# A change to a kernel

A Trainium2 kernel in raw Bass. Each change is traced through the code before it is run; then its result is given, and at the end why.

## The inputs

From the reference program:

~~~python
kernel_name = 'mk_xattn_seq_d1_seqx_r2_d9de99'
~~~

The reference program's inputs, by name, type and shape:

~~~text
x: float32 [16, 512, 1024]
ctx_2048: float32 [16, 512, 1024]
L0_xattn_theta_w: float32 [256, 512]
L0_xattn_theta_b: float32 [256]
L0_xattn_phi_w: float32 [256, 512]
L0_xattn_phi_b: float32 [256]
L0_xattn_g_w: float32 [256, 512]
L0_xattn_g_b: float32 [256]
L0_xattn_w_w: float32 [512, 256]
L0_xattn_w_b: float32 [512]
L0_xattn_bn_gamma: float32 [512]
L0_xattn_bn_beta: float32 [512]
L0_xattn_bn_mean: float32 [512]
L0_xattn_bn_var: float32 [512]
~~~

## The kernel

This version passes the check below. Lines that stand in the diff are not repeated here, as marked.

~~~python
from contextlib import ExitStack
import concourse.bass as bass
from concourse import mybir
F32 = mybir.dt.float32
F32R = mybir.dt.float32r
BF16 = mybir.dt.bfloat16
ALU = mybir.AluOpType
ACT = mybir.ActivationFunctionType
P = 128
EPS = 1e-5
def xattn_kernel(nc, x, ctx_in, theta_w, theta_b, phi_w, phi_b, g_w, g_b, w_w, w_b,
                 bn_gamma, bn_beta, bn_mean, bn_var, out):
    B, C, N = x.shape
    CI = theta_w.shape[0]
    KC = C // P
    KI = CI // P
    HALF = 512
    NH = N // HALF
    CH = N // P
    QT = 4
# ... lines 21 to 42 stand in the diff
        def sem(name):
            return ctx.enter_context(nc.semaphore(name))
        x_sb = [sb(f"x_sb{p}", [P, KC, N]) for p in range(2)]
        ctx_sb = sb("ctx_sb", [P, NK, QN])
        ctxT = sb("ctxT", [P, RING, C])
        ctxT_hi = sb("ctxT_hi", [P, CH, C], F32R)
        ctxT_lo = sb("ctxT_lo", [P, CH, C], F32R)
        x_hi = sb("x_hi", [P, KC, N], F32R)
        x_lo = sb("x_lo", [P, KC, N], F32R)
        th_hi = sb("th_hi", [P, KI, N], F32R)
        th_lo = sb("th_lo", [P, KI, N], F32R)
        gram_hi = sb("gram_hi", [P, UPPER], F32R)
        gram_lo = sb("gram_lo", [P, UPPER], F32R)
# ... lines 56 to 63 stand in the diff
        wt_lo = sb("wt_lo", [P, KC, CI], F32R)
        wp_hi = sb("wp_hi", [P, KC, CI], F32R)
        wp_lo = sb("wp_lo", [P, KC, CI], F32R)
        z_hi = sb("z_hi", [P, KC, C], F32R)
        z_lo = sb("z_lo", [P, KC, C], F32R)
        phi_nat = sb("phi_nat", [P, KI, C])
        zb_row = sb("zb_row", [P, C])
        bp_row = sb("bp_row", [P, CI])
        ctx_sum = sb("ctx_sum", [P, C])
# ... lines 73 to 78 stand in the diff
        p1_raw = sb("p1_raw", [P, KI])
        p1 = sb("p1", [P, KI])
        vec_rows = sb("vec_rows", [5 * KC + 3 * KI, P])
        vec_cols = sb("vec_cols", [P, 5 * KC + 3 * KI])
        bt_col, bp_col, bg_col = (vec_cols[:, 5 * KC + i * KI:5 * KC + (i + 1) * KI] for i in range(3))
        nbp_col = sb("nbp_col", [P, KI])
# ... lines 85 to 90 stand in the diff
        wsT = x_sb[1][:, 3, :].rearrange("p (k o) -> p k o", k=KI)
        theta_nat = stage[:, 0:KI * C].rearrange("p (k c) -> p k c", k=KI)
# ... lines 93 to 106 stand in the diff
        wide_done = sem("wide_done")
        zb_done, zb_taken = sem("zb_done"), sem("zb_taken")
        split_hi = sem("split_hi")
        ctxT_made = sem("ctxT_made")
        ctxT_hi_made = sem("ctxT_hi_made")
        ctxT_lo_made = sem("ctxT_lo_made")
        ctxT_used = sem("ctxT_used")
        sum_split = sem("sum_split")
# ... lines 115 to 136 stand in the diff
                body(2 * t, t, 0, True, True)
                body(2 * t + 1, t, 1, True, True)
            body(B - 2, B // 2 - 1, 0, True, False)
            body(B - 1, B // 2 - 1, 1, False, False)
        block = ctx.enter_context(nc.Block())
        @block.sync
        def _(sp):
            def load_ctx(b):
                src = ctx_in[b].rearrange("(k q) (a n) -> a q k n", q=32, a=QT)
                for a in range(QT):
                    sp.dma_start(ctx_sb[32 * a:32 * a + 32, :, :], src[a]).then_inc(in_ctx, 16)
            def load_x(b, par):
                sp.dma_start(x_sb[par][:, :, :], x[b].rearrange("(m p) n -> p m n", p=P)).then_inc(in_x[par], 16)
            sp.dma_start(w_nat, w_w.rearrange("(m p) c -> p m c", p=P)).then_inc(in_w1, 16)
            row = 0
            for v in (w_b, bn_gamma, bn_beta, bn_mean, bn_var, theta_b, phi_b, g_b):
                rows = v.shape[0] // P
                sp.dma_start(vec_rows[row:row + rows, :], v.rearrange("(m p) -> m p", p=P)).then_inc(in_vec, 16)
                row += rows
            sp.dma_start(g_nat, g_w.rearrange("(k p) c -> p k c", p=P)).then_inc(in_w2, 16)
            load_ctx(0)
            sp.dma_start(phi_nat[:, :, :], phi_w.rearrange("(k p) c -> p k c", p=P)).then_inc(in_w3, 16)
            sp.dma_start(theta_nat, theta_w.rearrange("(k p) c -> p k c", p=P)).then_inc(in_w4, 16)
            sp.dma_start(bp_row[:, :], phi_b.partition_broadcast(P)).then_inc(in_bp, 16)
            load_x(0, 0)
            sp.wait_ge(ctxT_made, CH)
            load_ctx(1)
            sp.wait_ge(work_done, SETUP_GROUPS - 4)
            sp.wait_ge(zb_done, 1)
            load_x(1, 1)
            def body(b, half, par, nxt, nxt2):
                if nxt2:
# ... lines 169 to 175 stand in the diff
                    load_x(b + 2, par)
            batches(sp, body)
            sp.wait_ge(stored, 16 * KC * B)
        @block.gpsimd
        def _(pool):
            nc.gpsimd.memset(ident[:, :], 0.0).then_inc(ident_done, 1)
            pool.wait_ge(ident_done, 1)
            nc.gpsimd.affine_select(out=ident[:, :], in_=ident[:, :], compare_op=ALU.not_equal, fill=1.0, base=0,
                                    pattern=[[-1, P]], channel_multiplier=1).then_inc(ident_done, 1)
            nc.gpsimd.memset(ones_r[:, :].bitcast(F32), 1.0).then_inc(ones_done, 1)
            def prep_ctx(b, first=False):
                for c in range(CH):
                    src = ctxT[:, c % RING, :]
                    if first:
                        pool.wait_ge(ctxT_made, c + 1)
                    else:
                        if c == 0:
                            pool.wait_ge(sum_split, 2 * b)
                        pool.wait_ge(ctxT_hi_made, CH * b + (c + 1))
                        nc.gpsimd.tensor_tensor(ctxT_lo[:, c, :], src, f(ctxT_hi[:, c, :]),
                                                ALU.subtract).then_inc(ctxT_lo_made, 1)
                    if c == 0:
                        nc.gpsimd.tensor_copy(ctx_sum[:, :], src).then_inc(ctxT_used, 1)
                    else:
                        pool.wait_ge(ctxT_used, CH * b + c)
                        if c == CH - 1:
                            nc.gpsimd.tensor_tensor(sum_hi[:, :], ctx_sum[:, :], src, ALU.add).then_inc(sum_split, 1)
                        nc.gpsimd.tensor_tensor(ctx_sum[:, :], ctx_sum[:, :], src, ALU.add).then_inc(ctxT_used, 1)
                pool.wait_ge(ctxT_used, CH * b + CH)
                pool.wait_ge(sum_split, 2 * b + 1)
                nc.gpsimd.tensor_tensor(sum_lo[:, :], ctx_sum[:, :], f(sum_hi[:, :]), ALU.subtract).then_inc(sum_split, 1)
            def prep_x(b, par):
                for k in range(KC):
                    pool.wait_ge(x_hi_made, KC * b + (k + 1))
                    nc.gpsimd.tensor_tensor(x_lo[:, k, :], x_sb[par][:, k, :], f(x_hi[:, k, :]),
                                            ALU.subtract).then_inc(x_lo_made, 1)
            prep_ctx(0, first=True)
            prep_x(0, 0)
            def body(b, half, par, nxt, nxt2):
                if nxt:
                    prep_ctx(b + 1)
                    prep_x(b + 1, 1 - par)
            batches(pool, body)
        @block.scalar
        def _(act):
            def hi(dst, src, sem_):
                nc.scalar.activation(dst, src, ACT.Copy).then_inc(sem_, 1)
            def ctx_hi(b, c):
                act.wait_ge(ctxT_made, CH * b + (c + 1))
                hi(ctxT_hi[:, c, :], ctxT[:, c % RING, :], ctxT_hi_made)
            def prep_x(b, half, par):
# ... lines 227 to 232 stand in the diff
                ctx_hi(0, c)
            for g in range(KC):
                act.wait_ge(work_done, 3 + g)
                hi(z_hi[:, g, :], wbank[(2 + g) % NW][:, :], split_hi)
            for g, dst in ((6, wp_hi[:, 0:2, :]), (7, wp_hi[:, 2:4, :]), (8, wt_hi[:, 0:2, :]), (9, wt_hi[:, 2:4, :])):
                act.wait_ge(work_done, g + 1)
# ... lines 239 to 267 stand in the diff
                theta(1)
                if nxt:
                    prep_x(b + 1, half + (1 if par else 0), 1 - par)
            batches(act, body)
        @block.vector
        def _(dve):
            steps = [0]
            def chain(ins):
                steps[0] += 1
                ins.then_inc(vec_step, 1)
                dve.wait_ge(vec_step, steps[0])
            def transpose_chunk(b, c, free):
                if free:
                    dve.wait_ge(ctxT_used, CH * b + (c + 1 - RING))
                nc.vector.transpose(ctxT[:, c % RING, :].rearrange("p (k q) -> p k q", q=32),
                                    ctx_sb[:, :, 32 * c:32 * c + 32]).then_inc(ctxT_made, 1)
            dve.wait_ge(vec_turned, 1)
            chain(nc.vector.tensor_copy(vec_cols[:, :], gbank[1][:, 0:5 * KC + 3 * KI]))
            wb_, gamma_, beta_, mean_, var_ = (vec_cols[:, i * KC:(i + 1) * KC] for i in range(5))
            ve, root, r0, r2, r3, r4, wm = (tmp[:, i, :] for i in range(7))
            chain(nc.vector.tensor_scalar(ve, var_, EPS, None, ALU.add))
            dve.wait_ge(root_done, 1)
            chain(nc.vector.reciprocal(r0, root))
            chain(nc.vector.tensor_tensor(r2, r0, r0, ALU.mult))
            chain(nc.vector.tensor_tensor(r3, r2, ve, ALU.mult))
            chain(nc.vector.tensor_scalar(r4, r3, -0.5, 1.5, ALU.mult, ALU.add))
            chain(nc.vector.tensor_tensor(r2, r0, r4, ALU.mult))
            chain(nc.vector.tensor_tensor(scale[:, :], r2, gamma_, ALU.mult))
            chain(nc.vector.tensor_tensor(wm, wb_, mean_, ALU.subtract))
            chain(nc.vector.tensor_tensor(r3, wm, scale[:, :], ALU.mult))
            chain(nc.vector.tensor_tensor(const[:, :], r3, beta_, ALU.add))
            nc.vector.tensor_scalar(nbp_col[:, :], bp_col[:, :], float(N), None, ALU.mult).then_inc(wide_done, 1)
            dve.wait_ge(in_w1, 16)
            for m in range(KC):
                nc.vector.tensor_scalar(ws_nat[:, m, :], w_nat[:, m, :], scale[:, m:m + 1], 1.0 / N,
                                        ALU.mult, ALU.mult).then_inc(wide_done, 1)
            dve.wait_ge(ones_done, 1)
            for k in range(KI):
                nc.vector.tensor_scalar(bg_wide[:, k, :], f(ones_r[:, :]), bg_col[:, k:k + 1], None,
                                        ALU.mult).then_inc(wide_done, 1)
            for k in range(KI):
                dve.wait_ge(work_done, k + 1)
                nc.vector.tensor_copy(wsT[:, k, :], wbank[k][:, :]).then_inc(work_free, 1)
            dve.wait_ge(in_ctx, 16 * QT)
            def first_lo(c):
                dve.wait_ge(ctxT_hi_made, c + 1)
                nc.vector.tensor_tensor(ctxT_lo[:, c, :], ctxT[:, c % RING, :], f(ctxT_hi[:, c, :]),
                                        ALU.subtract).then_inc(ctxT_lo_made, 1)
            for c in range(CH):
                transpose_chunk(0, c, c >= RING)
                if c > 0:
                    first_lo(c - 1)
            first_lo(CH - 1)
            for g in range(KC):
                dve.wait_ge(split_hi, g + 1)
                nc.vector.tensor_tensor(z_lo[:, g, :], wbank[(2 + g) % NW][:, :], f(z_hi[:, g, :]),
                                        ALU.subtract).then_inc(work_free, 1)
            dve.wait_ge(zb_done, 1)
            nc.vector.tensor_copy(zb_row[:, :], gbank[0][:, :]).then_inc(zb_taken, 1)
            for g, dh, dl in ((6, wp_hi[:, 0:2, :], wp_lo[:, 0:2, :]), (7, wp_hi[:, 2:4, :], wp_lo[:, 2:4, :]),
                              (8, wt_hi[:, 0:2, :], wt_lo[:, 0:2, :]), (9, wt_hi[:, 2:4, :], wt_lo[:, 2:4, :])):
                dve.wait_ge(split_hi, g - 1)
                nc.vector.tensor_tensor(dl, wbank[g % NW][:, :].rearrange("p (k c) -> p k c", k=2), f(dh),
                                        ALU.subtract).then_inc(work_free, 1)
            dve.wait_ge(in_bp, 16)
# ... lines 333 to 376 stand in the diff
                    nc.vector.tensor_tensor(t_lo[:, m, :], stage[:, r * CI:(r + 1) * CI], f(t_hi[:, m, :]),
                                            ALU.subtract).then_inc(t_lo_made, 1)
                for r, m in enumerate(T_ORDER):
                    dve.wait_ge(t_done, KC * b + (r + 1))
                    nc.vector.scalar_tensor_tensor(out=stage[:, r * CI:(r + 1) * CI], in0=bp_row[:, :],
                                                   scalar=s_col[:, m:m + 1],
                                                   in1=gbank[T_BANK[r]][:, 0:CI],
                                                   op0=ALU.mult, op1=ALU.add).then_inc(t_taken, 1)
# ... lines 385 to 395 stand in the diff
                                                   scalar=p1[:, k:k + 1], in1=gbank[Q_BANK[k]][:, :],
                                                   op0=ALU.mult, op1=ALU.add).then_inc(q_taken, 1)
                    if k > 0:
                        q_lo_part(k - 1)
                q_lo_part(KI - 1)
# ... lines 401 to 410 stand in the diff
        @block.tensor
        def _(pe):
            def mm(dst, lhsT, rhs, start, stop):
                return nc.tensor.matmul(dst, lhsT, rhs, start=start, stop=stop, skip_group_check=True)
            def setup():
                pe.wait_ge(ident_done, 2)
                pe.wait_ge(in_vec, 16 * 8)
                rows = 5 * KC + 3 * KI
                nc.tensor.transpose(gbank[1][:, 0:rows], vec_rows[:, :], ident[0:rows, 0:rows]).then_inc(vec_turned, 1)
                pe.wait_ge(wide_done, 1 + KC)
                for k in range(KI):
                    for m in range(KC):
                        ins = nc.tensor.transpose(wbank[k][:, m * P:(m + 1) * P], ws_nat[:, m, k * P:(k + 1) * P],
                                                  ident[:, :])
                    ins.then_inc(work_done, 1)
                pe.wait_ge(in_w2, 16)
                pe.wait_ge(work_free, KI)
                for j in range(KC):
                    for k in range(KI):
                        ins = nc.tensor.matmul(wbank[(2 + j) % NW][:, :], g_nat[:, k, j * P:(j + 1) * P], wsT[:, k, :],
                                               start=k == 0, stop=k == KI - 1)
                    ins.then_inc(work_done, 1)
                pe.wait_ge(wide_done, 1 + KC + KI)
                for k in range(KI):
                    ins = nc.tensor.matmul(gbank[0][:, :], bg_wide[:, k, :], wsT[:, k, :], start=k == 0,
                                           stop=k == KI - 1)
                ins.then_inc(zb_done, 1)
                for name, nat, first in ((in_w3, phi_nat, 6), (in_w4, theta_nat, 8)):
                    pe.wait_ge(name, 16)
                    for g in range(2):
                        pe.wait_ge(work_free, first + g - NW + 1)
                        for j in range(2):
                            for k in range(KI):
                                c = 2 * g + j
                                ins = nc.tensor.transpose(
                                    wbank[(first + g) % NW][:, j * CI + k * P:j * CI + (k + 1) * P],
                                    nat[:, k, c * P:(c + 1) * P], ident[:, :])
# ... lines 448 to 490 stand in the diff
                    for j in range(KC):
                        g_h, g_l = gram_block(gram_hi, low_hi, j, m), gram_block(gram_lo, low_lo, j, m)
                        mm(dst, g_h, wp_hi[:, j, :], j == 0, False)
                        mm(dst, g_h, wp_lo[:, j, :], False, False)
                        ins = mm(dst, g_l, wp_hi[:, j, :], False, j == KC - 1)
                    ins.then_inc(t_done, 1)
# ... lines 497 to 514 stand in the diff
                pe.wait_ge(t_taken, KC * b + 3)
                for r, j in enumerate(T_ORDER):
                    pe.wait_ge(t_lo_made, KC * b + (r + 1))
                    for k in range(KI):
                        dst = gbank[Q_BANK[k]][:, :]
                        t_h, t_l = t_hi[:, j, k * P:(k + 1) * P], t_lo[:, j, k * P:(k + 1) * P]
                        mm(dst, t_h, z_hi[:, j, :], r == 0, False)
                        mm(dst, t_h, z_lo[:, j, :], False, False)
                        ins = mm(dst, t_l, z_hi[:, j, :], False, r == KC - 1)
                        if r == KC - 1:
# ... lines 525 to 549 stand in the diff
_INS = ['x', 'ctx_2048', 'L0_xattn_theta_w', 'L0_xattn_theta_b', 'L0_xattn_phi_w', 'L0_xattn_phi_b',
        'L0_xattn_g_w', 'L0_xattn_g_b', 'L0_xattn_w_w', 'L0_xattn_w_b', 'L0_xattn_bn_gamma',
        'L0_xattn_bn_beta', 'L0_xattn_bn_mean', 'L0_xattn_bn_var']
_OUT = ((16, 512, 1024), 'float32')
def kernel(**inputs):
    import numpy as _np
    import concourse.bacc as _bacc
    from concourse import mybir as _mybir
    from concourse.bass_utils import run_bass_kernel_spmd as _run
    nc = _bacc.Bacc("TRN2", target_bir_lowering=False, num_devices=1, dynamic_dma_scratch_size=1024)
    arrays, args = {}, []
    for name in _INS:
        a = _np.ascontiguousarray(inputs[name])
        arrays[f"in_{name}_dram"] = a
        args.append(nc.dram_tensor(f"in_{name}_dram", a.shape, _mybir.dt.from_np(a.dtype), kind="ExternalInput").ap())
    shape, dtype = _OUT
    args.append(nc.dram_tensor("out_0_dram", shape, _mybir.dt.from_np(_np.dtype(dtype)), kind="ExternalOutput").ap())
    xattn_kernel(nc, *args)
    r = _run(nc, [arrays], core_ids=[0])
    return r.results[0]["out_0_dram"]
~~~

## The check

Each version is built for the chip and then run in the instruction-level simulator with its race detector on. The run must end, and the outputs must be finite and agree with the reference within bounds. A version can fail by a data race, a semaphore race, a deadlock, NaN or inf, wrong values, a read of memory that it has not written, or a refusal by the build. The simulator fills memory that was never written with NaN and refuses most reads of bytes that still belong to an earlier tile. The race detector takes semaphore waits and drains, with what follows from them, as order. Queue order serves between TensorE's matmuls and transposes, except in the row-tile case below; on another engine it does not order a compute instruction's write after an earlier compute instruction's read, whatever the distance. It also counts as data races, when nothing orders them, two engines on one PSUM bank and 32-partition quadrant, reads included; two matmuls from different row tiles of one tiling mode into one bank and quadrant; and two Pool instructions in which different Q7 cores both read or both write the same 16 partitions, the cores being counted from each operand's start partition. A wait on an engine's compute instruction covers its earlier compute instructions. Most reads of SBUF or PSUM bytes last written under another tensor's name are refused, padding included.

## Change 1, to the kernel above

~~~diff
--- before.py
+++ after.py
@@ -21,22 +21,22 @@
     QN = N // QT
     NK = C // 32
     RING = 4
-    EARLY = 6
     assert CH * 32 == QN and NH * HALF == N
-    ROW0 = [sum((KC - r) * P for r in range(i)) for i in range(KC)]
-    UPPER = ROW0[-1] + P
-    BANK_OF_ROW = [0, 1, 2, 2]
-    BANK_SPAN = [(ROW0[0], ROW0[1]), (ROW0[1], ROW0[2]), (ROW0[2], UPPER)]
-    LOWER = [(3, 2), (2, 1), (3, 1), (1, 0), (2, 0), (3, 0)]
+    HELD = [(0, 0), (0, 1), (0, 2), (1, 1), (1, 2), (1, 3), (2, 2), (2, 3), (3, 0), (3, 3)]
+    UPPER = len(HELD) * P
+    BANK_SPAN = [(0, 3 * P), (3 * P, 6 * P), (6 * P, UPPER)]
+    LOWER = [(3, 2), (0, 3), (1, 0), (2, 1), (3, 1), (2, 0)]
+    TURNED_EARLY = [(0, 0, 0), (1, 1, 0), (2, 2, 0), (3, 1, 1), (4, 2, 1), (6, 2, 2), (8, 0, 3)]
+    TURNED_LATE = [(5, 3, 1), (7, 3, 2), (9, 3, 3)]
+    LAST_OF_BANK = (2, 5, 9)
+    PLAIN = [(0, 3, 0), (3, 6, 5), (6, 9, 10), (9, 10, 15)]
     T_BANK = [0, 1, 2, 0]
     Q_BANK = [1, 2]
-    T_ORDER = [3, 2, 1, 0]
+    T_ORDER = [2, 3, 1, 0]
     NW = 5
     SETUP_GROUPS = 10
-    G_S, G_LOW, G_TH, G_OUT = 0, 1, 3, 7
-    GROUPS = G_OUT + KC * NH
-    def seq(b, pos):
-        return b * GROUPS + (SETUP_GROUPS + pos)
+    NO = KC * NH
+    NT = KI * NH
     with ExitStack() as ctx:
         def sb(name, shape, dt=F32):
             return ctx.enter_context(nc.sbuf_tensor(name, shape, dt))
@@ -56,8 +56,7 @@
         low_hi = sb("low_hi", [P, len(LOWER), P], F32R)
         low_lo = sb("low_lo", [P, len(LOWER), P], F32R)
         stage = sb("stage", [P, UPPER])
-        t_hi = sb("t_hi", [P, KC, CI], F32R)
-        t_lo = sb("t_lo", [P, KC, CI], F32R)
+        mt = sb("mt", [P, KC, C], F32R)
         q_hi = sb("q_hi", [P, KI, C], F32R)
         q_lo = sb("q_lo", [P, KI, C], F32R)
         wt_hi = sb("wt_hi", [P, KC, CI], F32R)
@@ -73,6 +72,7 @@
         sum_hi = sb("sum_hi", [P, C], F32R)
         sum_lo = sb("sum_lo", [P, C], F32R)
         ident = sb("ident", [P, P])
+        ident_r = sb("ident_r", [P, P], F32R)
         ones_r = sb("ones_r", [P, P], F32R)
         junk = sb("junk", [P, KI, C], BF16)
         s_col = sb("s_col", [P, KC])
@@ -85,6 +85,9 @@
         tmp = sb("tmp", [P, 8, KC])
         const = sb("const", [P, KC])
         scale = sb("scale", [P, KC])
+        m_flat = mt[:, :, :].rearrange("p a b -> p (a b)")
+        t_hi = mt[:, 0:2, :].rearrange("p a (b c) -> p (a b) c", b=2)
+        t_lo = mt[:, 2:4, :].rearrange("p a (b c) -> p (a b) c", b=2)
         g_nat = x_sb[1][:, 0, :].rearrange("p (k c) -> p k c", k=KI)
         w_nat = x_sb[1][:, 1, :].rearrange("p (m c) -> p m c", m=KC)
         ws_nat = x_sb[1][:, 2, :].rearrange("p (m c) -> p m c", m=KC)
@@ -93,14 +96,17 @@
         bg_wide = stage[:, KI * C:KI * C + KI * P].rearrange("p (k c) -> p k c", k=KI)
         gbank = [ctx.enter_context(nc.psum_tensor(f"gbank{i}", [P, HALF], F32)) for i in range(3)]
         wbank = [ctx.enter_context(nc.psum_tensor(f"wbank{i}", [P, HALF], F32)) for i in range(NW)]
-        def bank(pos):
-            return wbank[(SETUP_GROUPS + pos) % NW]
+        M_BANK = [wbank[0], wbank[3], wbank[0], wbank[3]]
+        S_BANK = wbank[4]
+        LOW_BANK = [wbank[0], wbank[3]]
+        TH_BANK = [[wbank[1], wbank[2]], [wbank[4], wbank[0]]]
+        OUT_BANK = [[wbank[1], wbank[2]], [wbank[3], gbank[0]], [wbank[4], wbank[0]], [wbank[1], wbank[2]]]
         in_w1, in_w2, in_w3, in_vec, in_bp = (sem(n) for n in ("in_w1", "in_w2", "in_w3", "in_vec", "in_bp"))
         in_w4 = sem("in_w4")
         in_ctx = sem("in_ctx")
         in_x = [sem(f"in_x{p}") for p in range(2)]
         stored = sem("stored")
-        ident_done, ones_done = sem("ident_done"), sem("ones_done")
+        ident_done, ones_done, ident_r_made = sem("ident_done"), sem("ones_done"), sem("ident_r_made")
         vec_step = sem("vec_step")
         vec_turned = sem("vec_turned")
         root_done = sem("root_done")
@@ -115,22 +121,28 @@
         x_hi_made, x_lo_made = sem("x_hi_made"), sem("x_lo_made")
         gram_chunk = sem("gram_chunk")
         gram_row = sem("gram_row")
+        m_done, m_made = sem("m_done"), sem("m_made")
         gram_f32 = sem("gram_f32")
         gram_hi_made, gram_lo_made = sem("gram_hi_made"), sem("gram_lo_made")
-        low_hi_made = sem("low_hi_made")
-        s_made = sem("s_made")
-        th_hi_made = sem("th_hi_made")
+        low_done, low_hi_made, low_lo_made = (sem(n) for n in ("low_done", "low_hi_made", "low_lo_made"))
+        s_done, s_made, s_taken = (sem(n) for n in ("s_done", "s_made", "s_taken"))
+        th_done, th_hi_made, th_lo_made = (sem(n) for n in ("th_done", "th_hi_made", "th_lo_made"))
         t_done, t_taken, t_hi_made, t_lo_made = (sem(n) for n in ("t_done", "t_taken", "t_hi_made", "t_lo_made"))
         q_done, q_taken, q_hi_made, q_lo_made = (sem(n) for n in ("q_done", "q_taken", "q_hi_made", "q_lo_made"))
         work_done = sem("work_done")
         work_free = sem("work_free")
+        out_done = sem("out_done")
         def f(ap):
             return ap.bitcast(F32)
-        def upper(tile, j, i):
-            at = ROW0[j] + (i - j) * P
+        def held(tile, j, i):
+            at = HELD.index((j, i)) * P
             return tile[:, at:at + P]
         def gram_block(up, low, j, i):
-            return upper(up, j, i) if j <= i else low[:, LOWER.index((j, i)), :]
+            return held(up, j, i) if (j, i) in HELD else low[:, LOWER.index((j, i)), :]
+        def gram_bank(place):
+            i = min(place // 3, 2)
+            at = place * P - BANK_SPAN[i][0]
+            return gbank[i][:, at:at + P]
         def batches(eng, body):
             with_pairs = (B - 2) // 2
             with eng.Fori(0, with_pairs) as t:
@@ -169,7 +181,7 @@
                     sp.wait_ge(ctxT_made, CH * b + 2 * CH)
                     load_ctx(b + 2)
                 for m in range(KC):
-                    sp.wait_ge(work_free, seq(b, G_OUT + NH * (m + 1)))
+                    sp.wait_ge(work_free, NO * b + (SETUP_GROUPS + NH * (m + 1)))
                     sp.dma_start(out[b].rearrange("(m p) n -> m p n", p=P)[m], x_sb[par][:, m, :]).then_inc(stored, 16)
                 if nxt2:
                     sp.wait_ge(stored, b * (16 * KC) + 16 * KC)
@@ -227,6 +239,8 @@
                 act.wait_ge(in_x[par], 16 * half + 16)
                 for k in range(KC):
                     hi(x_hi[:, k, :], x_sb[par][:, k, :], x_hi_made)
+            act.wait_ge(ident_done, 2)
+            hi(ident_r[:, :], ident[:, :], ident_r_made)
             act.wait_ge(vec_step, 2)
             nc.scalar.activation(tmp[:, 1, :], tmp[:, 0, :], ACT.Sqrt).then_inc(root_done, 1)
             for c in range(CH):
@@ -239,29 +253,40 @@
                 hi(dst, wbank[g % NW][:, :].rearrange("p (k c) -> p k c", k=2), split_hi)
             prep_x(0, 0, 0)
             def body(b, half, par, nxt, nxt2):
-                if nxt:
-                    for c in range(EARLY):
-                        act.wait_ge(gram_chunk, (CH - 1) * b + (c + 1))
+                def next_hi(c):
+                    if nxt:
+                        act.wait_ge(gram_chunk, CH * b + (c + 1))
                         ctx_hi(b + 1, c)
+                for i in range(KC):
+                    if i < KC - 1:
+                        act.wait_ge(m_done, (KC - 1) * b + (i + 1))
+                    else:
+                        next_hi(0)
+                        act.wait_ge(gram_chunk, CH * b + CH)
+                    hi(mt[:, i, :], M_BANK[i][:, :], m_made)
+                next_hi(1)
                 for i, (a, z) in enumerate(BANK_SPAN):
-                    act.wait_ge(gram_row, 3 * b + (i + 1))
-                    hi(stage[:, a:z], gbank[i][:, 0:z - a], gram_f32)
+                    act.wait_ge(gram_f32, 3 * b + (i + 1))
+                    hi(gram_hi[:, a:z], stage[:, a:z], gram_hi_made)
+                next_hi(2)
                 for g in range(2):
-                    act.wait_ge(work_done, seq(b, G_LOW + g + 1))
+                    act.wait_ge(low_done, 2 * b + (g + 1))
                     hi(low_hi[:, 3 * g:3 * g + 3, :],
-                       bank(G_LOW + g)[:, 0:3 * P].rearrange("p (j c) -> p j c", j=3), low_hi_made)
+                       LOW_BANK[g][:, 0:3 * P].rearrange("p (j c) -> p j c", j=3), low_hi_made)
                 def theta(m):
                     for h in range(NH):
-                        act.wait_ge(work_done, seq(b, G_TH + NH * m + h + 1))
-                        nc.scalar.activation(th_hi[:, m, h * HALF:(h + 1) * HALF], bank(G_TH + NH * m + h)[:, :],
+                        act.wait_ge(th_done, NT * b + (NH * m + h + 1))
+                        nc.scalar.activation(th_hi[:, m, h * HALF:(h + 1) * HALF], TH_BANK[m][h][:, :],
                                              ACT.Identity, bias=bt_col[:, m:m + 1]).then_inc(th_hi_made, 1)
+                next_hi(3)
                 theta(0)
-                if nxt:
-                    for c in range(EARLY, CH):
-                        ctx_hi(b + 1, c)
+                next_hi(4)
+                next_hi(5)
                 for r, m in enumerate(T_ORDER):
                     act.wait_ge(t_taken, KC * b + (r + 1))
                     hi(t_hi[:, m, :], stage[:, r * CI:(r + 1) * CI], t_hi_made)
+                next_hi(6)
+                next_hi(7)
                 for k in range(KI):
                     act.wait_ge(q_taken, KI * b + (k + 1))
                     hi(q_hi[:, k, :], stage[:, k * C:(k + 1) * C], q_hi_made)
@@ -333,44 +358,43 @@
             def body(b, half, par, nxt, nxt2):
                 if nxt:
                     dve.wait_ge(in_ctx, b * (16 * QT) + 32 * QT)
-                    for c in range(EARLY):
+                    for c in range(RING):
                         transpose_chunk(b + 1, c, True)
-                dve.wait_ge(work_done, seq(b, G_S + 1))
-                s_all = bank(G_S)
-                for i in range(KC):
-                    nc.vector.tensor_tensor_reduce(junk[:, 0, i * P:(i + 1) * P], s_all[:, i * P:(i + 1) * P], ident[:, :], 1.0, 0.0,
-                                                   ALU.mult, ALU.add, s_col[:, i:i + 1]).then_inc(s_made, 1)
-                for k in range(KI):
-                    if k == 1:
-                        dve.wait_ge(s_made, 6 * b + KC)
-                    ins = nc.vector.tensor_tensor_reduce(junk[:, 1 - k, :], s_all[:, :], phi_nat[:, k, :], 1.0, 0.0,
-                                                         ALU.mult, ALU.add, p1_raw[:, k:k + 1])
-                    ins.then_inc(s_made, 1)
-                dve.wait_ge(s_made, 6 * b + 6)
-                nc.vector.tensor_tensor(p1[:, :], p1_raw[:, :], nbp_col[:, :], ALU.add).then_inc(work_free, 1)
+                for i, (a, z, m) in enumerate(PLAIN):
+                    g = min(i, 2)
+                    if i < 3:
+                        dve.wait_ge(gram_row, 3 * b + (i + 1))
+                    at = a * P - BANK_SPAN[g][0]
+                    ins = nc.vector.tensor_tensor(stage[:, a * P:z * P], gbank[g][:, at:at + (z - a) * P],
+                                                  f(m_flat[:, m * P:(m + z - a) * P]), ALU.add)
+                    if i != 2:
+                        ins.then_inc(gram_f32, 1)
                 for i, (a, z) in enumerate(BANK_SPAN):
-                    dve.wait_ge(gram_f32, 3 * b + (i + 1))
-                    nc.vector.tensor_copy(gram_hi[:, a:z], stage[:, a:z]).then_inc(gram_hi_made, 1)
                     dve.wait_ge(gram_hi_made, 3 * b + (i + 1))
                     nc.vector.tensor_tensor(gram_lo[:, a:z], stage[:, a:z], f(gram_hi[:, a:z]),
                                             ALU.subtract).then_inc(gram_lo_made, 1)
                 for g in range(2):
                     dve.wait_ge(low_hi_made, 2 * b + (g + 1))
                     nc.vector.tensor_tensor(low_lo[:, 3 * g:3 * g + 3, :],
-                                            bank(G_LOW + g)[:, 0:3 * P].rearrange("p (j c) -> p j c", j=3),
+                                            LOW_BANK[g][:, 0:3 * P].rearrange("p (j c) -> p j c", j=3),
                                             f(low_hi[:, 3 * g:3 * g + 3, :]),
-                                            ALU.subtract).then_inc(work_free, 1)
+                                            ALU.subtract).then_inc(low_lo_made, 1)
                 def theta(m):
                     for h in range(NH):
-                        dve.wait_ge(th_hi_made, KI * NH * b + (NH * m + h + 1))
+                        dve.wait_ge(th_hi_made, NT * b + (NH * m + h + 1))
                         cols = slice(h * HALF, (h + 1) * HALF)
-                        nc.vector.scalar_tensor_tensor(out=th_lo[:, m, cols], in0=bank(G_TH + NH * m + h)[:, :],
+                        nc.vector.scalar_tensor_tensor(out=th_lo[:, m, cols], in0=TH_BANK[m][h][:, :],
                                                        scalar=bt_col[:, m:m + 1], in1=f(th_hi[:, m, cols]),
-                                                       op0=ALU.add, op1=ALU.subtract).then_inc(work_free, 1)
+                                                       op0=ALU.add, op1=ALU.subtract).then_inc(th_lo_made, 1)
+                dve.wait_ge(s_done, b + 1)
+                for i in range(KC):
+                    nc.vector.tensor_tensor_reduce(junk[:, 0, i * P:(i + 1) * P], S_BANK[:, i * P:(i + 1) * P], ident[:, :], 1.0, 0.0,
+                                                   ALU.mult, ALU.add, s_col[:, i:i + 1]).then_inc(s_made, 1)
                 theta(0)
                 if nxt:
-                    for c in range(EARLY, CH):
-                        transpose_chunk(b + 1, c, True)
+                    transpose_chunk(b + 1, 4, True)
+                    transpose_chunk(b + 1, 5, True)
+                dve.wait_ge(s_made, 6 * b + KC)
                 def t_lo_part(r):
                     m = T_ORDER[r]
                     dve.wait_ge(t_hi_made, KC * b + (r + 1))
@@ -385,11 +409,19 @@
                     if r > 0:
                         t_lo_part(r - 1)
                 t_lo_part(KC - 1)
+                for k in range(KI):
+                    nc.vector.tensor_tensor_reduce(junk[:, k, :], S_BANK[:, :], phi_nat[:, k, :], 1.0, 0.0,
+                                                   ALU.mult, ALU.add, p1_raw[:, k:k + 1]).then_inc(s_made, 1)
+                dve.wait_ge(s_made, 6 * b + 6)
+                nc.vector.tensor_tensor(p1[:, :], p1_raw[:, :], nbp_col[:, :], ALU.add).then_inc(s_taken, 1)
+                if nxt:
+                    transpose_chunk(b + 1, 6, True)
+                    transpose_chunk(b + 1, 7, True)
                 def q_lo_part(k):
                     dve.wait_ge(q_hi_made, KI * b + (k + 1))
                     nc.vector.tensor_tensor(q_lo[:, k, :], stage[:, k * C:(k + 1) * C], f(q_hi[:, k, :]),
                                             ALU.subtract).then_inc(q_lo_made, 1)
-                dve.wait_ge(work_free, seq(b, G_S + 1))
+                dve.wait_ge(s_taken, b + 1)
                 for k in range(KI):
                     dve.wait_ge(q_done, KI * b + (k + 1))
                     nc.vector.scalar_tensor_tensor(out=stage[:, k * C:(k + 1) * C], in0=zb_row[:, :],
@@ -401,10 +433,9 @@
                 theta(1)
                 for m in range(KC):
                     for h in range(NH):
-                        pos = G_OUT + NH * m + h
                         cols = slice(h * HALF, (h + 1) * HALF)
-                        dve.wait_ge(work_done, seq(b, pos + 1))
-                        nc.vector.scalar_tensor_tensor(out=x_sb[par][:, m, cols], in0=bank(pos)[:, :],
+                        dve.wait_ge(out_done, NO * b + (NH * m + h + 1))
+                        nc.vector.scalar_tensor_tensor(out=x_sb[par][:, m, cols], in0=OUT_BANK[m][h][:, :],
                                                        scalar=const[:, m:m + 1], in1=x_sb[par][:, m, cols],
                                                        op0=ALU.add, op1=ALU.add).then_inc(work_free, 1)
             batches(dve, body)
@@ -448,43 +479,63 @@
                         ins.then_inc(work_done, 1)
             setup()
             pe.wait_ge(zb_taken, 1)
+            pe.wait_ge(work_free, SETUP_GROUPS)
+            pe.wait_ge(ident_r_made, 1)
             def body(b, half, par, nxt, nxt2):
-                def own(pos):
-                    pe.wait_ge(work_free, seq(b, pos - NW + 1))
+                def hi_of(c, i):
+                    return ctxT_hi[:, c, i * P:(i + 1) * P]
+                pe.wait_ge(work_free, NO * b + (SETUP_GROUPS + 4 - NO))
                 for c in range(CH):
-                    pe.wait_ge(ctxT_lo_made, CH * b + (c + 1))
-                    for i in range(KC):
-                        base = 0 if i < 3 else ROW0[3] - ROW0[2]
-                        dst = gbank[BANK_OF_ROW[i]][:, base:base + C - i * P]
-                        h_i = ctxT_hi[:, c, i * P:(i + 1) * P]
-                        l_i = ctxT_lo[:, c, i * P:(i + 1) * P]
-                        mm(dst, h_i, ctxT_hi[:, c, i * P:], c == 0 and i < 3, False)
-                        mm(dst, h_i, ctxT_lo[:, c, i * P:], False, False)
-                        ins = mm(dst, l_i, ctxT_hi[:, c, i * P:], False, c == CH - 1)
-                        if c == CH - 1 and i != 2:
+                    pe.wait_ge(ctxT_hi_made, CH * b + (c + 1))
+                    mm(gbank[0][:, 0:3 * P], hi_of(c, 0), ctxT_hi[:, c, 0:3 * P], c == 0, False)
+                    mm(gbank[1][:, 0:3 * P], hi_of(c, 1), ctxT_hi[:, c, P:4 * P], c == 0, False)
+                    mm(gbank[2][:, 0:2 * P], hi_of(c, 2), ctxT_hi[:, c, 2 * P:4 * P], c == 0, False)
+                    mm(gbank[2][:, 2 * P:4 * P], hi_of(c, 3),
+                       ctxT_hi[:, c, :].rearrange("p (k q) -> p k q", q=P)[:, 0::3, :], False, False)
+                for i in range(KC):
+                    if i < 2:
+                        pe.wait_ge(work_free, NO * b + (SETUP_GROUPS + (6, 3)[i] - NO))
+                    else:
+                        pe.wait_ge(m_made, KC * b + (i - 1))
+                    for c in range(CH):
+                        if i == 0:
+                            pe.wait_ge(ctxT_lo_made, CH * b + (c + 1))
+                        ins = mm(M_BANK[i][:, :], hi_of(c, i), ctxT_lo[:, c, :], c == 0, c == CH - 1)
+                        if i == KC - 1:
+                            ins.then_inc(gram_chunk, 1)
+                    if i < KC - 1:
+                        ins.then_inc(m_done, 1)
+                pe.wait_ge(work_free, NO * b + (SETUP_GROUPS + 5 - NO))
+                pe.wait_ge(sum_split, 2 * b + 2)
+                mm(S_BANK[:, :], ones_r[:, :], sum_hi[:, :], True, False)
+                mm(S_BANK[:, :], ones_r[:, :], sum_lo[:, :], False, True).then_inc(s_done, 1)
+                def turned(blocks):
+                    for place, j, i in blocks:
+                        ins = mm(gram_bank(place), mt[:, j, i * P:(i + 1) * P], ident_r[:, :], False,
+                                 place in LAST_OF_BANK)
+                        if place in LAST_OF_BANK:
                             ins.then_inc(gram_row, 1)
-                    if c < CH - 1:
-                        ins.then_inc(gram_chunk, 1)
-                    if c == CH - 3:
-                        own(G_S)
-                        pe.wait_ge(sum_split, 2 * b + 2)
-                        mm(bank(G_S)[:, :], ones_r[:, :], sum_hi[:, :], True, False)
-                        mm(bank(G_S)[:, :], ones_r[:, :], sum_lo[:, :], False, True).then_inc(work_done, 1)
+                pe.wait_ge(m_made, KC * b + 3)
+                turned(TURNED_EARLY)
+                pe.wait_ge(m_made, KC * b + 4)
+                turned(TURNED_LATE)
                 def theta(m, ks):
                     for k in ks:
-                        if k == 0:
-                            for h in range(NH):
-                                own(G_TH + NH * m + h)
+                        if k == 0 and m == 0:
+                            pe.wait_ge(work_free, NO * b + SETUP_GROUPS)
+                        if k == 0 and m == 1:
+                            pe.wait_ge(s_taken, b + 1)
+                            pe.wait_ge(low_lo_made, 2 * b + 1)
                         if m == 0:
                             pe.wait_ge(x_lo_made, KC * b + (k + 1))
                         w_h, w_l = wt_hi[:, k, m * P:(m + 1) * P], wt_lo[:, k, m * P:(m + 1) * P]
                         for w, src in ((w_h, x_hi), (w_h, x_lo), (w_l, x_hi)):
                             for h in range(NH):
                                 last = k == KC - 1 and w is w_l
-                                ins = mm(bank(G_TH + NH * m + h)[:, :], w, src[:, k, h * HALF:(h + 1) * HALF],
+                                ins = mm(TH_BANK[m][h][:, :], w, src[:, k, h * HALF:(h + 1) * HALF],
                                          k == 0 and src is x_hi and w is w_h, last)
                                 if last:
-                                    ins.then_inc(work_done, 1)
+                                    ins.then_inc(th_done, 1)
                 def t_block(r):
                     m = T_ORDER[r]
                     dst = gbank[T_BANK[r]][:, 0:CI]
@@ -497,18 +548,17 @@
                 theta(0, (0, 1))
                 pe.wait_ge(gram_f32, 3 * b + 3)
                 for g in range(2):
-                    own(G_LOW + g)
                     for n in range(3):
                         j, i = LOWER[3 * g + n]
-                        ins = nc.tensor.transpose(bank(G_LOW + g)[:, n * P:(n + 1) * P], upper(stage, i, j), ident[:, :])
-                    ins.then_inc(work_done, 1)
+                        ins = nc.tensor.transpose(LOW_BANK[g][:, n * P:(n + 1) * P], held(stage, i, j), ident[:, :])
+                    ins.then_inc(low_done, 1)
                 theta(0, (2, 3))
                 pe.wait_ge(gram_lo_made, 3 * b + 3)
+                pe.wait_ge(low_lo_made, 2 * b + 1)
                 t_block(0)
-                pe.wait_ge(work_free, seq(b, G_LOW + 1))
                 t_block(1)
+                pe.wait_ge(low_lo_made, 2 * b + 2)
                 t_block(2)
-                pe.wait_ge(work_free, seq(b, G_LOW + 2))
                 pe.wait_ge(t_taken, KC * b + 1)
                 t_block(3)
                 theta(1, (0, 1))
@@ -525,25 +575,27 @@
                             ins.then_inc(q_done, 1)
                 theta(1, (2, 3))
                 def out_part(m, k):
-                    if k == 0:
-                        for h in range(NH):
-                            own(G_OUT + NH * m + h)
                     q_h, q_l = q_hi[:, k, m * P:(m + 1) * P], q_lo[:, k, m * P:(m + 1) * P]
                     for w, src in ((q_h, th_hi), (q_h, th_lo), (q_l, th_hi)):
                         for h in range(NH):
                             last = k == KI - 1 and w is q_l
-                            ins = mm(bank(G_OUT + NH * m + h)[:, :], w, src[:, k, h * HALF:(h + 1) * HALF],
+                            ins = mm(OUT_BANK[m][h][:, :], w, src[:, k, h * HALF:(h + 1) * HALF],
                                      k == 0 and src is th_hi and w is q_h, last)
                             if last:
-                                ins.then_inc(work_done, 1)
+                                ins.then_inc(out_done, 1)
                 pe.wait_ge(q_lo_made, KI * b + 1)
+                pe.wait_ge(th_lo_made, NT * b + NH)
+                pe.wait_ge(low_lo_made, 2 * b + 2)
+                pe.wait_ge(t_taken, KC * b + 4)
                 out_part(0, 0)
                 out_part(1, 0)
                 pe.wait_ge(q_lo_made, KI * b + 2)
-                pe.wait_ge(work_free, seq(b, G_TH + KI * NH))
+                pe.wait_ge(th_lo_made, NT * b + NT)
                 out_part(0, 1)
                 out_part(1, 1)
                 for m in (2, 3):
+                    if m == 3:
+                        pe.wait_ge(work_free, NO * b + (SETUP_GROUPS + NH))
                     out_part(m, 0)
                     out_part(m, 1)
             batches(pe, body)
~~~

### Trace

1. Hunks in order.
 - Constants: HELD, PLAIN, TURNED_*, LOWER and T_ORDER describe a new gram layout; `EARLY` and `seq` go.
 - SBUF: `mt` replaces `t_hi`/`t_lo`, which become views of it; `ident_r` is new.
 - PSUM: fixed banks M, S, LOW, TH and OUT replace the rotation.
 - Semaphores: per-purpose ones; `work_free` now rises 8 a batch.
 - SP: store thresholds.
 - ACT: makes ident_r, copies M, makes gram_hi, and places `next_hi` at eight points.
 - DVE: PLAIN adds, and the S work is split in two.
 - PE: H·H, M, S, turned blocks, theta, T, Q and out with new waits.

2. Algebra. Gram = HH + M + Mᵀ with M = hiᵀ·lo. Bank 2 gets row 2 at columns 0:2P and row 3 blocks 0 and 3 (`[:, 0::3, :]`) at 2P:4P, so places 6..9 are (2,2), (2,3), (3,0), (3,3), as HELD says. `turned` computes M(j,i)ᵀ, which belongs to block (i,j). Place 1 uses (1,0) for (0,1); place 8 uses (0,3) for (3,0); place 5 uses (3,1) for (1,3); place 9 uses (3,3). PLAIN: places 3..5 add flat 5,6,7 = M(1,1..3); places 6..8 add 10,11,12 = M(2,2), M(2,3), M(3,0); place 9 adds 15. All fit. Each LOWER (j,i) has (i,j) held, and 10 + 6 covers 16 blocks.

3. Does row 3's `start=False` at c=0 add onto stale data in gbank2? Row 2's start at c=0 clears the whole bank's bits, which the Trainium skill's PSUM page gives as the zero region of `first_mm`, so row 3 overwrites first and then accumulates. The turned blocks add where bits are set. Gram_row rises at places 2, 5 and 9, each after every other write of its bank.

4. PSUM reuse at the batch start. PE waits `8b+6`: four outs of b-1 drained, including gbank0 (out 1, h=1). Gbank1 and 2 held Q; PE waited q_lo_made 2 in b-1, which follows q_taken. M0 in wbank0 waits six drained (out 2 h=1 is sixth). M1 in wbank3 waits three. M2 and M3 wait m_made 1 and 2. S in wbank4 waits five (out 2 h=0). Theta 0 in wbank1,2 waits all eight. For b=0 every threshold is at most 10, and setup frees 2+4+4=10, waited for explicitly.

5. Later banks. LOW (0, 3) follows m_made 4. Theta 1 (4, 0) waits s_taken and low_lo_made 1. Out 0 (1, 2) waits th_lo_made 2; out 1 (3, gbank0) waits low_lo_made 2 and t_taken 4; out 2 (4, 0) waits th_lo_made 4; out 3 waits work_free +2. T in gbanks waits gram_f32 3, whose last increment is on PLAIN i=3, after the unsignalled i=2. ACT and DVE meet on LOW and TH banks only in sequence through low_hi_made and th_hi_made. No pair is left unordered.

6. The alias of mt. Can DVE's t_lo write overtake its own PLAIN read of mt rows 2,3? Between them DVE waits gram_hi_made 3, and ACT had waited gram_f32 3, so those reads completed. PE's turned reads precede t_done. ACT's t_hi write waits t_taken. In b+1, ACT writes mt after m_done; PE had waited t_lo_made and finished Q, covering DVE's reads of t_hi as well. RAW of mt in PLAIN goes through gram_row and PE's m_made waits: row 0 needs 3, the rest 4.

7. Stage. PLAIN in b overwrites Q data that DVE's q_lo_part read; gram_row follows PE's q_lo_made wait, which orders it. T results overwrite gram data: t_done follows PE's gram_lo_made 3 and the transposes. Gram_hi, now on ACT, is overwritten after gram_f32, hence after PE's T of b-1.

8. ctxT_hi/lo reuse. `next_hi(c)` waits gram_chunk 8b+c+1, now on M3's chunk c, the last reader of both hi and lo at c. Pool's lo write waits ctxT_hi_made. Now suspicious: S moved after M3, so does gram_chunk protect sum_hi? Not by itself. Pool writes sum_hi only after chunk 7's hi, and `next_hi(7)` follows ACT's t_taken waits; t_taken implies t_done, which PE signals after S. That closes it.

9. Junk and statistics. The s reduces write junk[:,0]; phi k=0 writes it again, a same-engine overwrite. `dve.wait_ge(s_made, 6 * b + KC)` separates them. s_made counts 4+2=6. p1 is read after s_taken.

10. Deadlock, ordinary batch. ACT's next_hi(0) needs DVE's first four transposes, which need ctxT_used up to 8b+8, all from prep_ctx(b). M3 is issued by PE without needing next_hi(0). Chunks 4 and 5 come after theta(0) on DVE, as on ACT; pool frees slots from chunks 0 and 1. ACT passes to t_hi; DVE's t_lo_part gets it; s_taken follows; chunks 6 and 7 need pool's 2 and 3, given by next_hi(2),(3). PE's theta(1) waits s_taken, whose T inputs it has already issued. q_hi follows next_hi(7). ACT's theta(1) follows q_hi, and PE's second theta(1) part follows Q without needing q_hi. No cycle. The last batch skips next_hi throughout.

11. Space, bytes per partition. x_sb 32K, ctx_sb 16K, ctxT 8K, ctxT_hi/lo 32K, x 32K, th 16K, gram 10K, low 6K, stage 5K, mt 8K, q 8K, wt/wp 16K, z 16K, phi_nat 4K, zb 2K, bp 1K, ctx_sum 2K, sums 4K, ident, ident_r and ones 1.5K, junk 2K: 221.5 KiB = 226816. Vec_rows 512 and small ones at 32-byte slots about 448 give 227776. 224 KiB less the 1024 scratch is 228352. About 576 bytes remain, so ident_r's 512 fit if nothing else large is reserved.

12. Legality. ident_r is written by ACT as F32R after ident_done 2 and read after ident_r_made. Mt is written as F32R. PLAIN has one PSUM input. The strided moving operand [P,2,128] against a flat [P,256] output has equal counts and a legal partition dim; whether the builder compares dimensions is not shown, and the Trainium skill does not say.

13. Weighing. No order, count or value fault was found. The riskiest access is pool's sum_hi overwrite against the moved S matmuls, closed by ACT's `act.wait_ge(t_taken, KC * b + (r + 1))` before `next_hi(7)`. Residual doubt lies in the tight space and the strided operand. The forecast is a pass.

Verdict before the run: it passes the check (chance of passing: 80 in 100).

### Result

The version passed the check. It also gave the right result on a Trainium2 chip.

## Why change 1 passed

A near version failed with a data race:

~~~text
PsumBankConflict: PSUM bank conflict (core 0): PE WRITE(wbank3) and the earlier Activation READ(wbank3) both use PSUM bank 6, partitions 0-31, and nothing orders them: the earlier instruction is Activation instruction #17 and engine PE is only synchronized with Activation instructions through #16.
Prior Instruction I-519 : ACT Activation wait:S[work_done]>=9 out=[dt.float32r@wt_hi_set:[[1024, 128], [1, 512]]] in=[dt.float32@wbank3_set:[[512, 128], [1, 512]], 0, 1, 0] func=ActivationFunctionType.Copy  update:S[split_hi]++1
[cut]
~~~

From that version to this one:

~~~diff
--- before.py
+++ after.py
@@ -284,8 +284,7 @@
                 next_hi(5)
                 for r, m in enumerate(T_ORDER):
-                    if r == 2:
-                        next_hi(6)
                     act.wait_ge(t_taken, KC * b + (r + 1))
                     hi(t_hi[:, m, :], stage[:, r * CI:(r + 1) * CI], t_hi_made)
+                next_hi(6)
                 next_hi(7)
                 for k in range(KI):
@@ -481,4 +480,5 @@
             setup()
             pe.wait_ge(zb_taken, 1)
+            pe.wait_ge(work_free, SETUP_GROUPS)
             pe.wait_ge(ident_r_made, 1)
             def body(b, half, par, nxt, nxt2):
~~~

The easiest place to break was batch 0's M1 write, PE into wbank3. Its own wait is `NO * b + (SETUP_GROUPS + (6, 3)[i] - NO)`, which is 10+3-8 = 5 at b=0. Setup group 8 also sits in wbank3 (8 % 5), and its drain is the ninth `work_free` increment (2+4+3), so 5 cannot cover it.

`pe.wait_ge(work_free, SETUP_GROUPS)` closes it. The tenth increment is DVE's group 9 subtract, which follows `dve.wait_ge(split_hi, g - 1)` at 8, hence both ACT copies into `wt_hi`; DVE's earlier read of wbank3 is covered too.

The near version lacks that line. Its other difference, an earlier `next_hi(6)`, touches no wbank. Its message names the ACT read of wbank3 into `wt_hi_set` as #17, with PE synchronized only through #16. That matches M0's wait, 10+6-8 = 8, which reaches group 7 and `split_hi` 6. The PE instruction is not named, but by the code it is M1: after setup, M1 is PE's first write to wbank3, and before the next one, M3, PE waits on `m_made`, which ACT raises after #17.

The kernel before the change was protected by `own(pos)`: position 3 reused wbank3 and waited 10+3-4 = 9. Fixed banks broke that link.

The deciding rule, two engines on one PSUM bank and quadrant needing order, comes from the message and agrees with the Trainium skill's PSUM page.

The trace in hindsight. Step 4 decided it: it recounted 2+4+4=10 and noted that this total is "waited for explicitly". It stopped at DVE's count and never followed `split_hi` to ACT's reads of the setup banks, the pair the near run reports; step 13 ranked the `sum_hi` overwrite as riskiest instead. Step 10 overstates one wait: `next_hi(0)` needs only the first of the four transposes (`ctxT_made` at 8b+9), which does not change its conclusion. 

Step 11 rests on a guessed 32-byte slot size, and step 12 left open whether the builder compares the `[0::3]` operand's dimensions with its flat output. The pass settles both for the build: the space fits and the operand is accepted. The stated chip result settles that the operand gives right values there.

To carry over. When a rotation of PSUM banks with one wait per reuse becomes a fixed assignment, check for the first loop trip that each bank's wait reaches its last setup reader on every engine, not just a steady-state count.
